# A change to a kernel

A Trainium2 kernel in raw Bass. Each change is traced through the code before it is run; then its result is given, and at the end why.

## The inputs

From the reference program:

~~~python
kernel_name = 'mk_adaln_d1_jaxref_r8_0e6775'
~~~

The reference program's inputs, by name, type and shape:

~~~text
L0_attn_x: float32 [4, 512, 128]
L0_attn_Wq: float32 [128, 128]
L0_attn_bq: float32 [128]
L0_attn_Wk: float32 [128, 32]
L0_attn_bk: float32 [32]
L0_attn_Wv: float32 [128, 32]
L0_attn_bv: float32 [32]
L0_attn_Wo: float32 [128, 128]
L0_attn_bo: float32 [128]
L0_ffn_W_in: float32 [2040, 128]
L0_ffn_b_in: float32 [2040]
L0_ffn_W_out: float32 [128, 2040]
L0_c: float32 [4, 128]
L0_wmod: float32 [128, 768]
~~~

## The kernel

This version passes the check below. Parts that the changes do not touch are left out, as marked.

~~~python
from contextlib import ExitStack
import concourse.bass as bass
from concourse import mybir
F32 = mybir.dt.float32
F32R = mybir.dt.float32r
BF16 = mybir.dt.bfloat16
ALU = mybir.AluOpType
ACT = mybir.ActivationFunctionType
AX = mybir.AxisListType
P = 128
D = 128
B, S = 4, 512
NT = S // P
G, HG, DH = 4, 4, 8
NH = G * HG
CONTEXT = 64
QB = 32
NQ = S // QB
WIN = CONTEXT + QB
PAD = CONTEXT
SCALE = DH ** -0.5
EPS = 1e-5
PAR, DEPTH = 8, 7
INNER = 2 ** DEPTH - 1
NODES = 2 ** (DEPTH + 1) - 1
BIG = 2.0 ** 80
RUNS = (3, 2, 1)
MASK_ROW = sum(RUNS) * DH
SHIFT_ROW = MASK_ROW + QB
SCORE_ROWS = 96
PHASES = 3
VW = G * DH
PV_ROWS = 2 * VW
QUAD = 4
NQUAD = NQ // QUAD
LN1_T, LN2_T, Q_PROJ, K_PROJ, V_PROJ, ROWS = range(6)
MAX_T = ROWS + NQ
COLS = MAX_T + 1
def col_step(b):
    return COLS + b + max(0, b // QUAD - 1)
def out_step(t):
    return COLS + min((t + 2) * QUAD, NQ) + t
STEPS = out_step(NT - 1) + 1
SPLIT = {Q_PROJ: 1, K_PROJ: 2, MAX_T: 3}
assert STEPS % 2 == 0
def reads(bank, step):
    return sum(n % 2 == bank and n not in SPLIT for n in range(step))
NP = 3
EXPS_AFTER = 6
ROW_TURNS = range(3, 6)
GATES = 6
LN1_STEPS = 2 * NT + 1
LN2_STEPS = 3
assert QUAD * QB == P and NQUAD == NT
def rows_of_turn(s):
    n, s = len(ROW_TURNS), s - ROW_TURNS[0]
    return list(range(NQ * s // n, NQ * (s + 1) // n)) if 0 <= s < n else []
def block_program(nc, x, wq, bq, wk, bk, wv, bv, wo, bo, w_in, b_in, w_out, c_t, wmod,
                  q_const, k_const, tree_in, ident_in, out):
    with ExitStack() as ctx:
        def sb(name, shape, dt=F32):
            return ctx.enter_context(nc.sbuf_tensor(name, shape, dt))
        def psum(name, shape):
            return ctx.enter_context(nc.psum_tensor(name, shape, F32))
        def sem(name):
            return ctx.enter_context(nc.semaphore(name))
# ... lines 67 to 73 left out
        c_sb, wmod_sb = sb("c_sb", [P, B]), sb("wmod_sb", [P, 6 * D])
        w_in_hi, w_out_hi = (sb(f"{n}_hi", [P, 2 * PAR, P], F32R) for n in ("w_in", "w_out"))
        w_in_lo, w_out_lo = (sb(f"{n}_lo", [P, 2 * PAR, P], F32R) for n in ("w_in", "w_out"))
        tree = sb("tree", [P, 2, P], BF16)
        ident = sb("ident", [P, P])
        silu_c = sb("silu_c", [P, B])
# ... lines 80 to 84 left out
        x_sb = sb("x_sb", [P, NT, D])
# ... lines 86 to 100 left out
        v_win = sb("v_win", [WIN, NQ, G * (2 * VW + DH)])
# ... lines 102 to 114 left out
        acts_hi, acts_lo = sb("acts_hi", [P, 2, 2, S], F32R), sb("acts_lo", [P, 2, 2, S], F32R)
# ... lines 116 to 119 left out
        inner_bank = [psum(f"inner_bank{i}", [P, 512]) for i in range(2)]
        leaf_bank = [psum(f"leaf_bank{i}", [P, 512]) for i in range(2)]
        sum_bank = psum("sum_bank", [P, 512])
        small_loaded, consts_loaded = sem("small_loaded"), sem("consts_loaded")
        attn_w_loaded, mlp_w_loaded = sem("attn_w_loaded"), sem("mlp_w_loaded")
        filled_once = sem("filled_once")
        filled_by_pool = sem("filled_by_pool")
        silu_c_ready, mod_ready = sem("silu_c_ready"), sem("mod_ready")
        gb_steps, gate_steps = sem("gb_steps"), sem("gate_steps")
        x_loaded, xb_ready = sem("x_loaded"), sem("xb_ready")
        ln1_steps, rstd1_ready, xn1_ready = sem("ln1_steps"), sem("rstd1_ready"), sem("xn1_ready")
        ln2_steps, rstd2_ready, xn2_ready = sem("ln2_steps"), sem("rstd2_ready"), sem("xn2_ready")
        bank_filled = sem("bank_filled")
# ... lines 133 to 138 left out
        v_ones, v_ready = sem("v_ones"), sem("v_ready")
# ... lines 140 to 142 left out
        w_split, acts_hi_ready, acts_lo_ready = sem("w_split"), sem("acts_hi_ready"), sem("acts_lo_ready")
        x1_kept_ready = sem("x1_kept_ready")
        logits_done, decided_ready = sem("logits_done"), sem("decided_ready")
        masked, acts_ready, summed = sem("masked"), sem("acts_ready"), sem("summed")
        y_t_ready, y_turned = sem("y_t_ready"), sem("y_turned")
        y_ready, y_stored = sem("y_ready"), sem("y_stored")
        STACK_DMAS = 16 * len(RUNS)
        N_SMALL, N_CONST, N_ATTN_W, N_MLP_W = 16 * 3, 16 * 2, 16 * 8, 16 * 4
        def wait(eng, s, per, n, k):
            k = max(k, 0)
            if isinstance(n, int) and n * per + k == 0:
                return
            eng.wait_ge(s, n * per + k)
        def wait_read(eng, a, step):
            if step in SPLIT:
                wait(eng, rest_ready, len(SPLIT), a, SPLIT[step])
            else:
                wait(eng, bank_read[step % 2], reads(step % 2, STEPS), a, reads(step % 2, step + 1))
        def wait_free(eng, a, step):
            if step >= 2:
                wait_read(eng, a, step - 2)
            else:
                wait(eng, bank_read[step % 2], reads(step % 2, STEPS), a, 0)
        def wait_filled(eng, a, step):
            wait(eng, bank_filled, STEPS, a, step + 1)
        def ln2_at(a):
            return (B, LN1_T) if isinstance(a, int) and a == B - 1 else (a + 1, LN2_T)
        def col(n):
            return bass.ds(n, 1) if not isinstance(n, int) else slice(n, n + 1)
        x_tiles = x.rearrange("b (t p) d -> b p t d", p=P)
        out_tiles = out.rearrange("b (t p) d -> b p t d", p=P)
        def by_head(ap, rows, h, blocks):
            return ap[rows, :].rearrange("p (b h q) -> p b h q", h=HG, q=QB)[:, 0:blocks, h, :]
        v_groups = v_win[:, :, :].rearrange("p b (g c) -> p b g c", g=G)
        block = ctx.enter_context(nc.Block())
        @block.sync
        def _(sp):
            sp.dma_start(c_sb[:, :], c_t).then_inc(small_loaded, 16)
            sp.dma_start(wmod_sb[:, :], wmod).then_inc(small_loaded, 16)
            sp.dma_start(ident[:, :], ident_in).then_inc(small_loaded, 16)
            sp.dma_start(wq_sb[:, :], wq).then_inc(attn_w_loaded, 16)
            sp.dma_start(bq_sb[:, :], bq).then_inc(attn_w_loaded, 16)
            sp.dma_start(wk_sb[:, :], wk).then_inc(attn_w_loaded, 16)
            sp.dma_start(bk_sb[:, :], bk).then_inc(attn_w_loaded, 16)
            sp.dma_start(wv_sb[:, :], wv).then_inc(attn_w_loaded, 16)
            sp.dma_start(bv_sb[:, :], bv).then_inc(attn_w_loaded, 16)
            sp.dma_start(wo_sb[:, :], wo).then_inc(attn_w_loaded, 16)
            sp.dma_start(bo_sb[:, :], bo).then_inc(attn_w_loaded, 16)
            sp.dma_start(tree[:, :, :], tree_in.bitcast(BF16)).then_inc(mlp_w_loaded, 16)
            def stack_q_and_k(a, before):
                if before is not None:
                    wait_filled(sp, before, col_step(NQ - 1))
                row = MASK_ROW
                for run, k_part, ready, n in ((1, k_third, third_ready, 2), (2, k_second, second_ready, 2),
                                              (3, k_first, first_ready, 2)):
                    row -= run * DH
                    if run == 1:
                        wait(sp, first_placed, HG, a, HG)
                    else:
                        wait(sp, later_placed, 2 * HG, a, (run - 1) * HG)
                    sp.dma_start(q_stack[row:row + run * DH, :, :, :].rearrange("p g b c -> p g (b c)"),
                                 q_part[0:run * VW, :, :, :].rearrange("p b h q -> p (b h q)"))\
                        .then_inc(q_stacked, 16)
                    wait(sp, ready, (len(SPLIT) if run == 3 else 2), a, n)
                    sp.dma_start(k_stack[row:row + run * DH, 0, :, PAD:], k_part[0:run * VW, :])\
                        .then_inc(k_stacked, 16)
            def stack_max(a):
                wait(sp, first_ready, len(SPLIT), a, len(SPLIT))
                wait(sp, rest_ready, len(SPLIT), a, len(SPLIT))
                sp.dma_start(q_stack[SHIFT_ROW:SHIFT_ROW + 2, :, :, :].rearrange("p g b c -> p (g b) c"),
                             max_part[:, :]).then_inc(shift_loaded, 16)
            sp.wait_ge(consts_loaded, N_CONST)
            stack_q_and_k(0, None)
            stack_max(0)
            stack_q_and_k(1, 0)
            with sp.Fori(0, B - 2) as i:
                stack_max(i + 1)
                stack_q_and_k(i + 2, i + 1)
            stack_max(B - 1)
        @block.gpsimd
        def _(pool):
            def load_x(n, a):
                if a is not None:
                    wait(pool, xn1_ready, 1, a, 1)
                    wait(pool, xb_ready, 1, a, 1)
                pool.dma_start(x_sb[:, :, :], x_tiles[n]).then_inc(x_loaded, 16)
            def store(f):
                wait(pool, y_ready, 1, f, 1)
                pool.dma_start(out_tiles[f], y[:, :, :]).then_inc(y_stored, 16)
                wait(pool, y_stored, 16, f, 1 * 16)
            def inverse_deviations(a):
                wait(pool, ln1_steps, LN1_STEPS, a, LN1_STEPS)
                pool.tensor_tensor(rstd[:, 0, :], var_eps[:, 0, :], minus_half[:, :], ALU.pow)\
                    .then_inc(rstd1_ready, 1)
            def inverse_deviations_2(a):
                for t in range(NT):
                    wait(pool, ln2_steps, NT * LN2_STEPS, a, (t + 1) * LN2_STEPS)
                    pool.tensor_tensor(rstd[:, 1, t:t + 1], var_eps[:, 1, t:t + 1], minus_half[:, t:t + 1],
                                       ALU.pow).then_inc(rstd2_ready, 1)
            def acts_low_parts(f, trees):
                for t in trees:
                    for n in range(2):
                        wait(pool, acts_ready, 2 * PAR, f, 2 * t + n + 1)
                        pool.tensor_tensor(acts_lo[:, t % 2, n, :], acts[:, t % 2, n, :],
                                           acts_hi[:, t % 2, n, :].bitcast(F32), ALU.subtract)\
                            .then_inc(acts_lo_ready, 1)
            load_x(0, None)
            pool.memset(minus_half[:, :], -0.5).then_inc(filled_by_pool, 1)
            pool.wait_ge(filled_by_pool, 1)
            inverse_deviations(0)
            load_x(1, 0)
            inverse_deviations(1)
            inverse_deviations_2(0)
            with pool.Fori(0, B - 2) as i:
                load_x(i + 2, i + 1)
                acts_low_parts(i, range(EXPS_AFTER))
                inverse_deviations(i + 2)
                inverse_deviations_2(i + 1)
                acts_low_parts(i, range(EXPS_AFTER, PAR))
                store(i)
            acts_low_parts(B - 2, range(EXPS_AFTER))
            inverse_deviations_2(B - 1)
            acts_low_parts(B - 2, range(EXPS_AFTER, PAR))
            store(B - 2)
            acts_low_parts(B - 1, range(PAR))
            store(B - 1)
        @block.scalar
        def _(act):
            act.dma_start(q_stack[MASK_ROW:, :, :, :].rearrange("p g b c -> p g (b c)"),
                          q_const.bitcast(BF16).rearrange("p (g c) -> p g c", g=1).to_broadcast([SCORE_ROWS - MASK_ROW, G, HG * S]))\
                .then_inc(consts_loaded, 16)
            act.dma_start(k_stack[MASK_ROW:, :, :, :].rearrange("p f g c -> p (f g) c"), k_const.bitcast(BF16))\
                .then_inc(consts_loaded, 16)
            act.dma_start(w_in_sb[:, :, :], w_in).then_inc(mlp_w_loaded, 16)
            act.dma_start(w_out_sb[:, :, :], w_out).then_inc(mlp_w_loaded, 16)
            act.dma_start(b_in_sb[:, :], b_in).then_inc(mlp_w_loaded, 16)
            act.wait_ge(small_loaded, N_SMALL)
            nc.scalar.activation(silu_c[:, :], c_sb[:, :], ACT.Silu).then_inc(silu_c_ready, 1)
            def first_h(a):
                if isinstance(a, int) and a == 0:
                    wait_read(act, 0, LN2_T)
                wait_filled(act, a, LN1_T)
                nc.scalar.activation(h1[:, PAD:], turn_bank[LN1_T % 2][:, :], ACT.Identity,
                                     bias=mod[:, 0, col(a)], scale=mod[:, 1, col(a)])\
                    .then_inc(bank_read[LN1_T % 2], 1)
            def first_parts(a):
                wait(act, q_stacked, STACK_DMAS, a, 0)
                wait(act, k_stacked, STACK_DMAS, a, 0)
                wait_filled(act, a, Q_PROJ)
                nc.scalar.activation(q_first[:, :], turn_bank[Q_PROJ % 2][:, :], ACT.Identity,
                                     bias=bq_sb[:, :]).then_inc(first_ready, 1)
                wait_filled(act, a, K_PROJ)
                nc.scalar.activation(k_first[:, :], turn_bank[K_PROJ % 2][:, :], ACT.Identity,
                                     bias=bk_sb[:, :]).then_inc(first_ready, 1)
                wait(act, first_ready, len(SPLIT), a, 1)
                for h in range(HG):
                    nc.scalar.activation(q_part[0:VW, :, h, :],
                                         q_first[h * VW:(h + 1) * VW, :].rearrange("p (b q) -> p b q", q=QB),
                                         ACT.Identity).then_inc(first_placed, 1)
            def round_max(a):
                wait_filled(act, a, MAX_T)
                wait(act, shift_loaded, 16, a, 0)
                nc.scalar.activation(max_part[0:G * NQ, :], turn_bank[MAX_T % 2][0:G * NQ, 0:P],
                                     ACT.Identity).then_inc(first_ready, 1)
            def exps(a):
                for b in range(NQ):
                    step = col_step(b)
                    wait_filled(act, a, step)
                    wait(act, pv_done, NQ, a, b - NP + 1)
                    nc.scalar.activation(probs[:, b % NP, :], turn_bank[step % 2][0:WIN, :], ACT.Exp,
                                         scale=SCALE).then_inc(bank_read[step % 2], 1)
                    if b % QUAD == 0 and b > 0:
                        sums(a, b // QUAD - 1)
                sums(a, NQUAD - 1)
            def sums(a, n):
                wait(act, pv_done, NQ, a, (n + 1) * QUAD)
                top = (n % 2) * PV_ROWS + VW
                for h in range(HG):
                    ins = nc.scalar.activation(
                        den[h * VW:(h + 1) * VW, n * P:(n + 1) * P].rearrange("p (b q) -> p b q", q=QB),
                        by_head(pv_bank, slice(top, top + VW), h, QUAD), ACT.Identity)
                ins.then_inc(den_ready, 1)
            def second_h(a):
                at, step = ln2_at(a)
                wait_filled(act, at, step)
                wait(act, logits_done, 2 * PAR, a, 0)
                for h, done in ((h2_hi, h2_hi_ready), (h2, bank_read[step % 2])):
                    nc.scalar.activation(h[:, :], turn_bank[step % 2][:, :], ACT.Identity,
                                         bias=mod[:, 2, col(a)], scale=mod[:, 3, col(a)]).then_inc(done, 1)
            def silus(t, f):
                for n, bank in enumerate((inner_bank, leaf_bank)):
                    wait(act, masked, 2 * PAR, f, 2 * t + n + 1)
                    if t >= 2:
                        wait(act, summed, PAR, f, t - 1)
                    for act_of, done in ((acts_hi, acts_hi_ready), (acts, acts_ready)):
                        nc.scalar.activation(act_of[:, t % 2, n, :], bank[t % 2][:, :], ACT.Silu,
                                             bias=b_in_sb[:, 2 * t + n:2 * t + n + 1]).then_inc(done, 1)
            def iteration(i, a, after):
                for t in range(EXPS_AFTER - 1):
                    silus(t, i)
                round_max(a)
                silus(EXPS_AFTER - 1, i)
                exps(a)
                silus(EXPS_AFTER, i)
                if after is not None:
                    first_h(after)
                silus(EXPS_AFTER + 1, i)
                second_h(a)
                if after is not None:
                    first_parts(after)
            first_h(0)
            act.wait_ge(attn_w_loaded, N_ATTN_W)
            first_parts(0)
            round_max(0)
            exps(0)
            first_h(1)
            second_h(0)
            first_parts(1)
            act.wait_ge(mlp_w_loaded, N_MLP_W)
            with act.Fori(0, B - 2) as i:
                iteration(i, i + 1, i + 2)
# ... lines 364 to 367 left out
        def _(dve):
            dve.memset(h1[:, 0:PAD], 0.0)
            dve.memset(neg_max[:, G * NQ:], 0.0)
            dve.memset(k_stack[0:MASK_ROW, :, :, 0:PAD], 0.0).then_inc(filled_once, 1)
            def fill_v():
                dve.memset(v_win[:, :, :], 0.0).then_inc(v_ones, 1)
                dve.wait_ge(v_ones, 1)
                dve.memset(v_groups[:, :, :, VW:VW + DH], 1.0).then_inc(v_ones, 1)
            def token_stats(a):
                wait(dve, x_loaded, 16, a, 16)
                for t in range(NT):
                    dve.bn_stats(stats[:, 0, t, :], x_sb[:, t, :]).then_inc(ln1_steps, 1)
                wait(dve, ln1_steps, LN1_STEPS, a, NT)
            def token_moments(a):
                for t in range(NT):
                    dve.bn_aggr(moments[:, 0, t, :], stats[:, 0, t, :]).then_inc(ln1_steps, 1)
                wait(dve, ln1_steps, LN1_STEPS, a, 2 * NT)
                dve.tensor_scalar(var_eps[:, 0, :], moments[:, 0, :, 1], EPS, None, ALU.add)\
                    .then_inc(ln1_steps, 1)
            def normalized(n, t, src):
                return dve.tensor_scalar(xn[:, n, t, :], src[:, t, :], moments[:, n, t, 0:1],
                                         rstd[:, n, t:t + 1], ALU.subtract, ALU.mult)
            def normalize(a):
                wait(dve, rstd1_ready, 1, a, 1)
                for t in range(NT):
                    ins = normalized(0, t, x_sb)
                ins.then_inc(xn1_ready, 1)
            def attention_bias(a):
                if not (isinstance(a, int) and a == 0):
                    wait_read(dve, a - 1, out_step(NT - 1))
                dve.tensor_tensor(xb[:, :, :], x_sb[:, :, :],
                                  bo_ga[:, col(a), :].to_broadcast([P, NT, D]), ALU.add)\
                    .then_inc(xb_ready, 1)
            def split_parts(a):
                wait(dve, q_stacked, STACK_DMAS, a, 0)
                wait(dve, k_stacked, STACK_DMAS, a, 0)
                sides = ((turn_bank[Q_PROJ % 2], bq_sb, q_first, q_rest, q_second, q_third),
                         (turn_bank[K_PROJ % 2], bk_sb, k_first, k_rest, k_second, k_third))
                for n, (bank, bias, first, rest, second, third) in enumerate(sides):
                    wait(dve, first_ready, len(SPLIT), a, n + 1)
                    dve.scalar_tensor_tensor(out=rest[:, :], in0=bank[:, :], scalar=bias[:, :], in1=first[:, :],
                                             op0=ALU.add, op1=ALU.subtract).then_inc(rest_ready, 1)
                for n, (bank, bias, first, rest, second, third) in enumerate(sides):
                    wait(dve, rest_ready, len(SPLIT), a, n + 1)
                    dve.tensor_copy(second[:, :], rest[:, :]).then_inc(second_ready, 1)
                for n, (bank, bias, first, rest, second, third) in enumerate(sides):
                    wait(dve, second_ready, 2, a, n + 1)
                    dve.tensor_tensor(third[:, :], rest[:, :], second[:, :], ALU.subtract).then_inc(third_ready, 1)
            def place_heads(a):
                for n, part in ((1, q_second), (2, q_third)):
                    if n == 2:
                        wait(dve, third_ready, 2, a, 1)
                    for h in range(HG):
                        dve.tensor_copy(q_part[n * VW:(n + 1) * VW, :, h, :],
                                        part[h * VW:(h + 1) * VW, :].rearrange("p (b q) -> p b q", q=QB))\
                            .then_inc(later_placed, 1)
            def phases(a):
                wait(dve, k_stacked, STACK_DMAS, a, STACK_DMAS)
                for n in range(1, PHASES):
                    dve.tensor_copy(k_stack[0:MASK_ROW, n, :, PAD:], k_stack[0:MASK_ROW, 0, :, PAD:])\
                        .then_inc(phases_ready, 1)
            def values(a):
                wait_filled(dve, a, V_PROJ)
                dve.tensor_tensor(
                    v_groups[:, :, :, 0:DH],
                    turn_bank[V_PROJ % 2][0:WIN, :].rearrange("p (b g d) -> p b g d", g=G, d=DH),
                    bv_sb[:, None, :].rearrange("p o (g d) -> p o g d", g=G)
                    .to_broadcast([WIN, NQ, G, DH]), ALU.add).then_inc(bank_read[V_PROJ % 2], 1)
            def row_max(a, b):
                wait_filled(dve, a, ROWS + b)
                dve.tensor_reduce(neg_max[:, b:G * NQ:NQ],
                                  turn_bank[(ROWS + b) % 2][:, 0:G * WIN].rearrange("p (g k) -> p g k", g=G),
                                  AX.X, ALU.max, negate=True).then_inc(bank_read[(ROWS + b) % 2], 1)
            def max_low_part(a):
                wait_filled(dve, a, MAX_T)
                wait(dve, first_ready, len(SPLIT), a, SPLIT[MAX_T])
                wait(dve, shift_loaded, 16, a, 0)
                dve.tensor_tensor(max_part[G * NQ:, :], turn_bank[MAX_T % 2][0:G * NQ, 0:P],
                                  max_part[0:G * NQ, :], ALU.subtract).then_inc(rest_ready, 1)
# ... lines 447 to 454 left out
            def divide(a, n):
                own = slice(n * P, (n + 1) * P)
                wait(dve, den_ready, NQUAD, a, n + 1)
                dve.reciprocal(inv_den[:, own], den[:, own]).then_inc(inv_ready, 1)
                wait(dve, pv_ready, NQUAD, a, n + 1)
                wait(dve, inv_ready, NQUAD, a, n + 1)
                dve.tensor_tensor(attn[:, own], pv[:, own], inv_den[:, own], ALU.mult).then_inc(attn_ready, 1)
            def first_residual(a, t):
                step = out_step(t)
                wait_filled(dve, a, step)
                if t == 0:
                    wait(dve, xb_ready, 1, a, 1)
                    wait(dve, x1_kept_ready, 1, a, 0)
                dve.tensor_tensor(x1[:, t, :], turn_bank[step % 2][:, 0:D], xb[:, t, :], ALU.add)\
                    .then_inc(bank_read[step % 2], 1)
                wait_read(dve, a, step)
                dve.bn_stats(stats[:, 1, t, :], x1[:, t, :]).then_inc(ln2_steps, 1)
                wait(dve, ln2_steps, NT * LN2_STEPS, a, t * LN2_STEPS + 1)
            def tile_moments(a, t):
                dve.bn_aggr(moments[:, 1, t, :], stats[:, 1, t, :]).then_inc(ln2_steps, 1)
                wait(dve, ln2_steps, NT * LN2_STEPS, a, t * LN2_STEPS + 2)
                dve.tensor_scalar(var_eps[:, 1, t:t + 1], moments[:, 1, t, 1:2], EPS, None, ALU.add)\
                    .then_inc(ln2_steps, 1)
            def normalize_2(a, t):
                wait(dve, rstd2_ready, NT, a, t + 1)
                normalized(1, t, x1).then_inc(xn2_ready, 1)
            def outputs(a, after):
                if after is not None:
                    token_stats(after)
                for t in range(NT):
                    products(a, t)
                    divide(a, t)
                    if t == 0 and after is not None:
                        token_moments(after)
                    first_residual(a, t)
                    if t > 0:
                        normalize_2(a, t - 1)
                    elif after is not None:
                        normalize(after)
                    tile_moments(a, t)
            def h2_low_part(a):
                wait_read(dve, *ln2_at(a))
                dve.tensor_tensor(h2_lo[:, :], h2[:, :], h2_hi[:, :].bitcast(F32), ALU.subtract)\
                    .then_inc(h2_lo_ready, 1)
            def keep_x1(a):
                dve.tensor_copy(x1_kept[:, :, :], x1[:, :, :]).then_inc(x1_kept_ready, 1)
            def decisions(t, f):
                wait(dve, logits_done, 2 * PAR, f, 2 * t + 1)
                if t >= 2:
                    wait(dve, masked, 2 * PAR, f, 2 * t - 2)
                dve.tensor_scalar(decided[:, t % 2, :], inner_bank[t % 2][:, :],
                                  b_in_sb[:, 2 * t:2 * t + 1], 0.0, ALU.add, ALU.is_gt)\
                    .then_inc(decided_ready, 1)
            def scale_sum(f):
                wait(dve, summed, PAR, f, PAR)
                dve.tensor_scalar(y_t[:, :], sum_bank[:, :], mod[:, 4, col(f)], None, ALU.mult)\
                    .then_inc(y_t_ready, 1)
            def second_residual(f):
                wait(dve, y_turned, 1, f, 1)
                wait(dve, x1_kept_ready, 1, f, 1)
                if isinstance(f, int):
                    wait(dve, y_stored, 16, f, 0)
                dve.tensor_tensor(y[:, :, :], sum_bank[:, :].rearrange("p (t d) -> p t d", d=D),
                                  x1_kept[:, :, :], ALU.add).then_inc(y_ready, 1)
# ... lines 519 to 528 left out
            def gates():
                wait_filled(dve, 0, LN2_T)
                m = turn_bank[LN2_T % 2][:, 0:5 * B].rearrange("p (j b) -> p j b", b=B)
                dve.tensor_copy(mod[:, 0:5:2, :], m[:, 0:5:2, :])
                dve.tensor_scalar(mod[:, 1:4:2, :], m[:, 1:4:2, :], 1.0, None, ALU.add)\
                    .then_inc(bank_read[LN2_T % 2], 1)
                wait_read(dve, 0, LN2_T)
                signed_size(gb_sign[:, :], gb_size[:, :], mod[:, 4, :], mod[:, 4, :], gb_steps, 0)
            def output_gates():
                dve.wait_ge(mod_ready, 1)
                m = sum_bank[:, :].rearrange("p (b d) -> p b d", d=D)
                signed_size(gate_sign[:, :, :], gate_size[:, :, :], ga[:, :, :], m, gate_steps, 0)
                dve.wait_ge(gate_steps, 4)
                dve.wait_ge(attn_w_loaded, N_ATTN_W)
                for src, dst in ((wo_sb, wo_ga), (bo_sb, bo_ga)):
                    dve.tensor_tensor(dst[:, :, :], src[:, None, :].to_broadcast([P, B, D]), ga[:, :, :],
                                      ALU.mult).then_inc(gate_steps, 1)
            def after_outputs(i, a, after):
                if i is not None:
                    decisions(EXPS_AFTER + 1, i)
                normalize_2(a, NT - 1)
                if after is not None:
                    attention_bias(after)
                h2_low_part(a)
                if after is not None:
                    split_parts(after)
                if i is not None:
                    scale_sum(i)
                if after is not None:
                    place_heads(after)
                    values(after)
                if i is not None:
                    second_residual(i)
                    wait(dve, y_ready, 1, i, 1)
                keep_x1(a)
            def iteration(i, a, after):
                for t in range(EXPS_AFTER + 1):
                    decisions(t, i)
                    if t == ROW_TURNS[0] - 1:
                        phases(a)
                    for b in rows_of_turn(t):
                        row_max(a, b)
                    if t == ROW_TURNS[-1]:
                        max_low_part(a)
                outputs(a, after)
                after_outputs(i, a, after)
            token_stats(0)
            token_moments(0)
            normalize(0)
            gates()
            fill_v()
            dve.wait_ge(attn_w_loaded, N_ATTN_W)
            split_parts(0)
            place_heads(0)
            dve.wait_ge(v_ones, 2)
            values(0)
            output_gates()
            dve.wait_ge(gate_steps, GATES)
            attention_bias(0)
            phases(0)
# ... lines 589 to 594 left out
            for n, (w, hi, lo) in enumerate(((w_in_sb, w_in_hi, w_in_lo), (w_out_sb, w_out_hi, w_out_lo))):
                dve.wait_ge(w_hi_ready, n + 1)
                dve.tensor_tensor(lo[:, :, :], w[:, :, :], hi[:, :, :].bitcast(F32), ALU.subtract)\
                    .then_inc(w_split, 1)
            outputs(0, 1)
            after_outputs(None, 0, 1)
            with dve.Fori(0, B - 2) as i:
                iteration(i, i + 1, i + 2)
            iteration(B - 2, B - 1, None)
            for t in range(PAR):
                decisions(t, B - 1)
            scale_sum(B - 1)
            second_residual(B - 1)
        @block.tensor
        def _(pe):
            def modulation():
                pe.wait_ge(silu_c_ready, 1)
                for j, part in enumerate((0, 1, 3, 4, 5)):
                    ins = pe.matmul(turn_bank[LN2_T % 2][:, j * B:(j + 1) * B],
                                    wmod_sb[:, part * D:(part + 1) * D],
                                    silu_c[:, :], start=True, stop=True)
                ins.then_inc(bank_filled, 1)
            def output_gate():
                for b in range(B):
                    ins = pe.matmul(sum_bank[:, b * D:(b + 1) * D], silu_c[:, b:b + 1].to_broadcast([P, P]),
                                    wmod_sb[:, 2 * D:3 * D], start=True, stop=True)
                ins.then_inc(mod_ready, 1)
            def turn_xn(n, at, step):
                wait_free(pe, at, step)
                for t in range(NT):
                    ins = pe.transpose(turn_bank[step % 2][:, t * P:(t + 1) * P], xn[:, n, t, :], ident[:, :])
                ins.then_inc(bank_filled, 1)
            def turn_first(a):
                wait(pe, xn1_ready, 1, a, 1)
                turn_xn(0, a, LN1_T)
            def turn_second(a):
                wait(pe, xn2_ready, NT, a, NT)
                turn_xn(1, *ln2_at(a))
            def project_q_and_k(a):
                wait_read(pe, a, LN1_T)
                wait_free(pe, a, Q_PROJ)
                pe.matmul(turn_bank[Q_PROJ % 2][:, :], wq_sb[:, :], h1[:, PAD:], start=True, stop=True)\
                    .then_inc(bank_filled, 1)
                wait_free(pe, a, K_PROJ)
                pe.matmul(turn_bank[K_PROJ % 2][:, :], wk_sb[:, :], h1[:, PAD:], start=True, stop=True)\
                    .then_inc(bank_filled, 1)
            def project_v(a):
                wait_free(pe, a, V_PROJ)
                for b in range(NQ):
                    ins = pe.matmul(turn_bank[V_PROJ % 2][0:WIN, b * VW:(b + 1) * VW],
                                    h1[:, b * QB:b * QB + WIN], wv_sb[:, :], start=True, stop=True)
                ins.then_inc(bank_filled, 1)
            def q_block(g, b, rows):
                return q_stack[0:rows, g, b, :]
            def k_window(g, b, rows):
                return k_stack[0:rows, b % PHASES, g, b * QB:b * QB + WIN]
# ... lines 651 to 661 left out
            def turn_max(a):
                wait_read(pe, a, MAX_T - 2)
                wait_read(pe, a, MAX_T - 1)
                pe.transpose(turn_bank[MAX_T % 2][:, 0:P], neg_max[:, :], ident[:, :])\
                    .then_inc(bank_filled, 1)
# ... lines 667 to 693 left out
            def attend(a):
                score_cols(a, 0)
                for b in range(1, NQ):
                    score_cols(a, b)
                    times_v(a, b - 1)
                    if b % QUAD == QUAD - 1 and b > QUAD:
                        project_out(a, b // QUAD - 1)
                times_v(a, NQ - 1)
            def project_out(a, t):
                step = out_step(t)
                wait(pe, attn_ready, NQUAD, a, t + 1)
                wait_free(pe, a, step)
                pe.matmul(turn_bank[step % 2][:, 0:D], attn[:, t * P:(t + 1) * P], wo_ga[:, col(a), :],
                          start=True, stop=True).then_inc(bank_filled, 1)
            def logits(t, n, f):
                if t + n == 0:
                    wait_read(pe, *ln2_at(f))
                    wait(pe, h2_lo_ready, 1, f, 1)
                if t >= 2:
                    wait(pe, acts_ready, 2 * PAR, f, 2 * (t - 2) + n + 1)
                into = (inner_bank, leaf_bank)[n][t % 2][:, :]
                for k, (w, h) in enumerate(((w_in_hi, h2_hi), (w_in_hi, h2_lo), (w_in_lo, h2_hi))):
                    ins = pe.matmul(into, w[:, 2 * t + n, :], h[:, :], start=(k == 0), stop=False,
                                    skip_group_check=True)
                ins.then_inc(logits_done, 1)
            def mask(t, n, f):
                if n == 0:
                    wait(pe, decided_ready, PAR, f, t + 1)
                pe.matmul((inner_bank, leaf_bank)[n][t % 2][:, :], tree[:, n, :], decided[:, t % 2, :],
                          start=False, stop=True, skip_group_check=True).then_inc(masked, 1)
            def sum_nodes(t, n, f):
                wait(pe, acts_hi_ready, 2 * PAR, f, 2 * t + n + 1)
                products = ((w_out_hi, acts_hi), (w_out_lo, acts_hi), (w_out_hi, acts_lo))
                for k, (w, h) in enumerate(products):
                    if h is acts_lo:
                        wait(pe, acts_lo_ready, 2 * PAR, f, 2 * t + n + 1)
                    ins = pe.matmul(sum_bank[:, :], w[:, 2 * t + n, :], h[:, t % 2, n, :],
                                    start=(t + n + k == 0), stop=(t == PAR - 1 and n == 1 and k == 2))
                if n == 1:
                    ins.then_inc(summed, 1)
            def turn_sum(f):
                wait(pe, y_t_ready, 1, f, 1)
                for t in range(NT):
                    ins = pe.transpose(sum_bank[:, t * P:(t + 1) * P], y_t[:, t * P:(t + 1) * P], ident[:, :])
                ins.then_inc(y_turned, 1)
            def tree_turn(s, f, a=None):
                rows = rows_of_turn(s) if a is not None else []
                for part, t in ((logits, s), (mask, s - 1), (sum_nodes, s - 2)):
                    for n in range(2):
                        if 0 <= t < PAR:
                            part(t, n, f)
                        if rows:
                            score_rows(a, rows.pop(0))
            def after_attend(i, a, after):
                def trees(part, t):
                    if i is not None:
                        part(t, 0, i)
                        part(t, 1, i)
                last = PAR - 1
                trees(mask, last - 1)
                trees(sum_nodes, last - 2)
                project_out(a, NT - 1)
                trees(logits, last)
                if after is not None:
                    turn_first(after)
                trees(mask, last)
                turn_second(a)
                trees(sum_nodes, last - 1)
                if after is not None:
                    project_q_and_k(after)
                trees(sum_nodes, last)
                if after is not None:
                    project_v(after)
                if i is not None:
                    turn_sum(i)
            def iteration(i, a, after):
                for s in range(EXPS_AFTER + 1):
                    tree_turn(s, i, a)
                    if s == ROW_TURNS[-1]:
                        turn_max(a)
                attend(a)
                after_attend(i, a, after)
            pe.wait_ge(small_loaded, N_SMALL)
            turn_first(0)
            modulation()
            pe.wait_ge(attn_w_loaded, N_ATTN_W)
            project_q_and_k(0)
            project_v(0)
            output_gate()
            pe.wait_ge(consts_loaded, N_CONST)
            pe.wait_ge(filled_once, 1)
            for b in range(NQ):
                score_rows(0, b)
            turn_max(0)
            pe.wait_ge(gate_steps, GATES)
            attend(0)
            after_attend(None, 0, 1)
            pe.wait_ge(mlp_w_loaded, N_MLP_W)
            pe.wait_ge(w_split, 2)
            with pe.Fori(0, B - 2) as i:
                iteration(i, i + 1, i + 2)
            iteration(B - 2, B - 1, None)
            for s in range(PAR + 2):
                tree_turn(s, B - 1)
            turn_sum(B - 1)
def as_bf16(constants):
    import numpy as np
    return (constants.view(np.uint32) >> 16).astype(np.uint16)
# ... lines 802 to 827 left out
def kernel(L0_attn_x, L0_attn_Wq, L0_attn_bq, L0_attn_Wk, L0_attn_bk, L0_attn_Wv, L0_attn_bv, L0_attn_Wo,
# ... lines 829 to 844 left out
    wk = np.tile(np.asarray(L0_attn_Wk).reshape(D, G, DH).transpose(0, 2, 1).reshape(D, VW), (1, P // VW))
    bk = np.tile(np.asarray(L0_attn_bk).reshape(G, DH).T.reshape(VW, 1), (P // VW, 1))
# ... lines 847 to 860 left out
    args = [nc.dram_tensor(f"in_{n}", a.shape, mybir.dt.from_np(a.dtype), kind="ExternalInput").ap()
            for n, a in arrays.items()]
    out = nc.dram_tensor("out", (B, S, D), F32, kind="ExternalOutput").ap()
# ... lines 864 to 867 left out
~~~

## The check

Each version is built for the chip and then run in the instruction-level simulator with its race detector on. The run must end, and the outputs must be finite and agree with the reference within bounds. A version can fail by a data race, a semaphore race, a deadlock, NaN or inf, wrong values, a read of memory that it has not written, or a refusal by the build. The simulator fills memory that was never written with NaN and refuses most reads of bytes that still belong to an earlier tile.

## Change 1, to the kernel above

~~~diff
--- before.py
+++ after.py
@@ -46,8 +46,8 @@
 def reads(bank, step):
     return sum(n % 2 == bank and n not in SPLIT for n in range(step))
 NP = 3
-EXPS_AFTER = 6
-ROW_TURNS = range(3, 6)
+LAST_TURN = 5
+ROW_TURNS = range(2, 5)
 GATES = 6
 LN1_STEPS = 2 * NT + 1
 LN2_STEPS = 3
@@ -126,7 +126,7 @@
         filled_by_pool = sem("filled_by_pool")
         silu_c_ready, mod_ready = sem("silu_c_ready"), sem("mod_ready")
         gb_steps, gate_steps = sem("gb_steps"), sem("gate_steps")
-        x_loaded, xb_ready = sem("x_loaded"), sem("xb_ready")
+        first_x_loaded, x_loaded, xb_ready = sem("first_x_loaded"), sem("x_loaded"), sem("xb_ready")
         ln1_steps, rstd1_ready, xn1_ready = sem("ln1_steps"), sem("rstd1_ready"), sem("xn1_ready")
         ln2_steps, rstd2_ready, xn2_ready = sem("ln2_steps"), sem("rstd2_ready"), sem("xn2_ready")
         bank_filled = sem("bank_filled")
@@ -222,9 +222,8 @@
         @block.gpsimd
         def _(pool):
             def load_x(n, a):
-                if a is not None:
-                    wait(pool, xn1_ready, 1, a, 1)
-                    wait(pool, xb_ready, 1, a, 1)
+                wait(pool, xn1_ready, NT, a, NT)
+                wait(pool, xb_ready, 1, a, 1)
                 pool.dma_start(x_sb[:, :, :], x_tiles[n]).then_inc(x_loaded, 16)
             def store(f):
                 wait(pool, y_ready, 1, f, 1)
@@ -246,7 +245,6 @@
                         pool.tensor_tensor(acts_lo[:, t % 2, n, :], acts[:, t % 2, n, :],
                                            acts_hi[:, t % 2, n, :].bitcast(F32), ALU.subtract)\
                             .then_inc(acts_lo_ready, 1)
-            load_x(0, None)
             pool.memset(minus_half[:, :], -0.5).then_inc(filled_by_pool, 1)
             pool.wait_ge(filled_by_pool, 1)
             inverse_deviations(0)
@@ -255,19 +253,23 @@
             inverse_deviations_2(0)
             with pool.Fori(0, B - 2) as i:
                 load_x(i + 2, i + 1)
-                acts_low_parts(i, range(EXPS_AFTER))
+                acts_low_parts(i, range(LAST_TURN + 1))
                 inverse_deviations(i + 2)
                 inverse_deviations_2(i + 1)
-                acts_low_parts(i, range(EXPS_AFTER, PAR))
+                acts_low_parts(i, range(LAST_TURN + 1, PAR))
                 store(i)
-            acts_low_parts(B - 2, range(EXPS_AFTER))
+            acts_low_parts(B - 2, range(LAST_TURN + 1))
             inverse_deviations_2(B - 1)
-            acts_low_parts(B - 2, range(EXPS_AFTER, PAR))
+            acts_low_parts(B - 2, range(LAST_TURN + 1, PAR))
             store(B - 2)
             acts_low_parts(B - 1, range(PAR))
             store(B - 1)
         @block.scalar
         def _(act):
+            act.dma_start(x_sb[:, :, :], x_tiles[0]).then_inc(first_x_loaded, 16)
+            act.wait_ge(small_loaded, N_SMALL)
+            nc.scalar.activation(silu_c[:, :], c_sb[:, :], ACT.Silu).then_inc(silu_c_ready, 1)
+            act.wait_ge(attn_w_loaded, N_ATTN_W)
             act.dma_start(q_stack[MASK_ROW:, :, :, :].rearrange("p g b c -> p g (b c)"),
                           q_const.bitcast(BF16).rearrange("p (g c) -> p g c", g=1).to_broadcast([SCORE_ROWS - MASK_ROW, G, HG * S]))\
                 .then_inc(consts_loaded, 16)
@@ -276,8 +278,6 @@
             act.dma_start(w_in_sb[:, :, :], w_in).then_inc(mlp_w_loaded, 16)
             act.dma_start(w_out_sb[:, :, :], w_out).then_inc(mlp_w_loaded, 16)
             act.dma_start(b_in_sb[:, :], b_in).then_inc(mlp_w_loaded, 16)
-            act.wait_ge(small_loaded, N_SMALL)
-            nc.scalar.activation(silu_c[:, :], c_sb[:, :], ACT.Silu).then_inc(silu_c_ready, 1)
             def first_h(a):
                 if isinstance(a, int) and a == 0:
                     wait_read(act, 0, LN2_T)
@@ -329,8 +329,9 @@
                 for h, done in ((h2_hi, h2_hi_ready), (h2, bank_read[step % 2])):
                     nc.scalar.activation(h[:, :], turn_bank[step % 2][:, :], ACT.Identity,
                                          bias=mod[:, 2, col(a)], scale=mod[:, 3, col(a)]).then_inc(done, 1)
-            def silus(t, f):
-                for n, bank in enumerate((inner_bank, leaf_bank)):
+            def silus(t, f, halves=(0, 1)):
+                for n in halves:
+                    bank = (inner_bank, leaf_bank)[n]
                     wait(act, masked, 2 * PAR, f, 2 * t + n + 1)
                     if t >= 2:
                         wait(act, summed, PAR, f, t - 1)
@@ -338,20 +339,20 @@
                         nc.scalar.activation(act_of[:, t % 2, n, :], bank[t % 2][:, :], ACT.Silu,
                                              bias=b_in_sb[:, 2 * t + n:2 * t + n + 1]).then_inc(done, 1)
             def iteration(i, a, after):
-                for t in range(EXPS_AFTER - 1):
+                for t in range(LAST_TURN):
                     silus(t, i)
                 round_max(a)
-                silus(EXPS_AFTER - 1, i)
+                silus(LAST_TURN, i)
                 exps(a)
-                silus(EXPS_AFTER, i)
+                silus(PAR - 2, i)
                 if after is not None:
                     first_h(after)
-                silus(EXPS_AFTER + 1, i)
+                silus(PAR - 1, i, [0])
                 second_h(a)
+                silus(PAR - 1, i, [1])
                 if after is not None:
                     first_parts(after)
             first_h(0)
-            act.wait_ge(attn_w_loaded, N_ATTN_W)
             first_parts(0)
             round_max(0)
             exps(0)
@@ -369,12 +370,16 @@
             dve.memset(h1[:, 0:PAD], 0.0)
             dve.memset(neg_max[:, G * NQ:], 0.0)
             dve.memset(k_stack[0:MASK_ROW, :, :, 0:PAD], 0.0).then_inc(filled_once, 1)
-            def fill_v():
-                dve.memset(v_win[:, :, :], 0.0).then_inc(v_ones, 1)
-                dve.wait_ge(v_ones, 1)
-                dve.memset(v_groups[:, :, :, VW:VW + DH], 1.0).then_inc(v_ones, 1)
+            def fill_v(half):
+                own = slice(half * NQ // 2, (half + 1) * NQ // 2)
+                dve.memset(v_win[:, own, :], 0.0).then_inc(v_ones, 1)
+                dve.wait_ge(v_ones, 2 * half + 1)
+                dve.memset(v_groups[:, own, :, VW:VW + DH], 1.0).then_inc(v_ones, 1)
             def token_stats(a):
-                wait(dve, x_loaded, 16, a, 16)
+                if isinstance(a, int) and a == 0:
+                    dve.wait_ge(first_x_loaded, 16)
+                else:
+                    wait(dve, x_loaded, 16, a - 1, 16)
                 for t in range(NT):
                     dve.bn_stats(stats[:, 0, t, :], x_sb[:, t, :]).then_inc(ln1_steps, 1)
                 wait(dve, ln1_steps, LN1_STEPS, a, NT)
@@ -387,11 +392,10 @@
             def normalized(n, t, src):
                 return dve.tensor_scalar(xn[:, n, t, :], src[:, t, :], moments[:, n, t, 0:1],
                                          rstd[:, n, t:t + 1], ALU.subtract, ALU.mult)
-            def normalize(a):
-                wait(dve, rstd1_ready, 1, a, 1)
-                for t in range(NT):
-                    ins = normalized(0, t, x_sb)
-                ins.then_inc(xn1_ready, 1)
+            def normalize(a, t):
+                if t == 0:
+                    wait(dve, rstd1_ready, 1, a, 1)
+                normalized(0, t, x_sb).then_inc(xn1_ready, 1)
             def attention_bias(a):
                 if not (isinstance(a, int) and a == 0):
                     wait_read(dve, a - 1, out_step(NT - 1))
@@ -489,8 +493,8 @@
                     first_residual(a, t)
                     if t > 0:
                         normalize_2(a, t - 1)
-                    elif after is not None:
-                        normalize(after)
+                    if after is not None:
+                        normalize(after, t)
                     tile_moments(a, t)
             def h2_low_part(a):
                 wait_read(dve, *ln2_at(a))
@@ -544,14 +548,14 @@
                     dve.tensor_tensor(dst[:, :, :], src[:, None, :].to_broadcast([P, B, D]), ga[:, :, :],
                                       ALU.mult).then_inc(gate_steps, 1)
             def after_outputs(i, a, after):
-                if i is not None:
-                    decisions(EXPS_AFTER + 1, i)
                 normalize_2(a, NT - 1)
                 if after is not None:
                     attention_bias(after)
                 h2_low_part(a)
+                decisions(0, a)
                 if after is not None:
                     split_parts(after)
+                decisions(1, a)
                 if i is not None:
                     scale_sum(i)
                 if after is not None:
@@ -562,27 +566,32 @@
                     wait(dve, y_ready, 1, i, 1)
                 keep_x1(a)
             def iteration(i, a, after):
-                for t in range(EXPS_AFTER + 1):
-                    decisions(t, i)
+                for t in range(LAST_TURN + 1):
+                    rows = rows_of_turn(t)
+                    for b in rows[:4]:
+                        row_max(a, b)
+                    decisions(t + 2, i)
+                    for b in rows[4:]:
+                        row_max(a, b)
                     if t == ROW_TURNS[0] - 1:
                         phases(a)
-                    for b in rows_of_turn(t):
-                        row_max(a, b)
                     if t == ROW_TURNS[-1]:
                         max_low_part(a)
                 outputs(a, after)
                 after_outputs(i, a, after)
+            fill_v(0)
             token_stats(0)
             token_moments(0)
-            normalize(0)
+            for t in range(NT):
+                normalize(0, t)
             gates()
-            fill_v()
             dve.wait_ge(attn_w_loaded, N_ATTN_W)
+            output_gates()
             split_parts(0)
             place_heads(0)
-            dve.wait_ge(v_ones, 2)
+            fill_v(1)
+            dve.wait_ge(v_ones, 4)
             values(0)
-            output_gates()
             dve.wait_ge(gate_steps, GATES)
             attention_bias(0)
             phases(0)
@@ -601,7 +610,7 @@
             with dve.Fori(0, B - 2) as i:
                 iteration(i, i + 1, i + 2)
             iteration(B - 2, B - 1, None)
-            for t in range(PAR):
+            for t in range(2, PAR):
                 decisions(t, B - 1)
             scale_sum(B - 1)
             second_residual(B - 1)
@@ -625,7 +634,7 @@
                     ins = pe.transpose(turn_bank[step % 2][:, t * P:(t + 1) * P], xn[:, n, t, :], ident[:, :])
                 ins.then_inc(bank_filled, 1)
             def turn_first(a):
-                wait(pe, xn1_ready, 1, a, 1)
+                wait(pe, xn1_ready, NT, a, NT)
                 turn_xn(0, a, LN1_T)
             def turn_second(a):
                 wait(pe, xn2_ready, NT, a, NT)
@@ -709,7 +718,9 @@
                 if t + n == 0:
                     wait_read(pe, *ln2_at(f))
                     wait(pe, h2_lo_ready, 1, f, 1)
-                if t >= 2:
+                if t < 2:
+                    wait(pe, acts_ready, 2 * PAR, f, 0)
+                else:
                     wait(pe, acts_ready, 2 * PAR, f, 2 * (t - 2) + n + 1)
                 into = (inner_bank, leaf_bank)[n][t % 2][:, :]
                 for k, (w, h) in enumerate(((w_in_hi, h2_hi), (w_in_hi, h2_lo), (w_in_lo, h2_hi))):
@@ -721,24 +732,30 @@
                     wait(pe, decided_ready, PAR, f, t + 1)
                 pe.matmul((inner_bank, leaf_bank)[n][t % 2][:, :], tree[:, n, :], decided[:, t % 2, :],
                           start=False, stop=True, skip_group_check=True).then_inc(masked, 1)
-            def sum_nodes(t, n, f):
-                wait(pe, acts_hi_ready, 2 * PAR, f, 2 * t + n + 1)
-                products = ((w_out_hi, acts_hi), (w_out_lo, acts_hi), (w_out_hi, acts_lo))
-                for k, (w, h) in enumerate(products):
-                    if h is acts_lo:
-                        wait(pe, acts_lo_ready, 2 * PAR, f, 2 * t + n + 1)
+            def sum_nodes(t, half, f):
+                products = [(n, w, h) for n in range(2)
+                            for w, h in ((w_out_hi, acts_hi), (w_out_lo, acts_hi))]
+                products += [(n, w_out_hi, acts_lo) for n in range(2)]
+                for k in ((0, 1), (2, 3, 4, 5))[half]:
+                    n, w, h = products[k]
+                    if w is w_out_hi:
+                        wait(pe, acts_hi_ready if h is acts_hi else acts_lo_ready, 2 * PAR, f, 2 * t + n + 1)
                     ins = pe.matmul(sum_bank[:, :], w[:, 2 * t + n, :], h[:, t % 2, n, :],
-                                    start=(t + n + k == 0), stop=(t == PAR - 1 and n == 1 and k == 2))
-                if n == 1:
+                                    start=(t + k == 0), stop=(t == PAR - 1 and k == 5))
+                if half == 1:
                     ins.then_inc(summed, 1)
             def turn_sum(f):
                 wait(pe, y_t_ready, 1, f, 1)
                 for t in range(NT):
                     ins = pe.transpose(sum_bank[:, t * P:(t + 1) * P], y_t[:, t * P:(t + 1) * P], ident[:, :])
                 ins.then_inc(y_turned, 1)
+            def first_logits(f):
+                for t in range(2):
+                    for n in range(2):
+                        logits(t, n, f)
             def tree_turn(s, f, a=None):
                 rows = rows_of_turn(s) if a is not None else []
-                for part, t in ((logits, s), (mask, s - 1), (sum_nodes, s - 2)):
+                for part, t in ((mask, s), (sum_nodes, s - 1), (logits, s + 2)):
                     for n in range(2):
                         if 0 <= t < PAR:
                             part(t, n, f)
@@ -753,21 +770,21 @@
                 trees(mask, last - 1)
                 trees(sum_nodes, last - 2)
                 project_out(a, NT - 1)
-                trees(logits, last)
                 if after is not None:
                     turn_first(after)
                 trees(mask, last)
+                trees(sum_nodes, last - 1)
                 turn_second(a)
-                trees(sum_nodes, last - 1)
                 if after is not None:
                     project_q_and_k(after)
+                first_logits(a)
                 trees(sum_nodes, last)
                 if after is not None:
                     project_v(after)
                 if i is not None:
                     turn_sum(i)
             def iteration(i, a, after):
-                for s in range(EXPS_AFTER + 1):
+                for s in range(LAST_TURN + 1):
                     tree_turn(s, i, a)
                     if s == ROW_TURNS[-1]:
                         turn_max(a)
@@ -776,10 +793,10 @@
             pe.wait_ge(small_loaded, N_SMALL)
             turn_first(0)
             modulation()
+            output_gate()
             pe.wait_ge(attn_w_loaded, N_ATTN_W)
             project_q_and_k(0)
             project_v(0)
-            output_gate()
             pe.wait_ge(consts_loaded, N_CONST)
             pe.wait_ge(filled_once, 1)
             for b in range(NQ):
@@ -787,13 +804,13 @@
             turn_max(0)
             pe.wait_ge(gate_steps, GATES)
             attend(0)
+            pe.wait_ge(w_split, 2)
             after_attend(None, 0, 1)
             pe.wait_ge(mlp_w_loaded, N_MLP_W)
-            pe.wait_ge(w_split, 2)
             with pe.Fori(0, B - 2) as i:
                 iteration(i, i + 1, i + 2)
             iteration(B - 2, B - 1, None)
-            for s in range(PAR + 2):
+            for s in range(PAR + 1):
                 tree_turn(s, B - 1)
             turn_sum(B - 1)
 def as_bf16(constants):
~~~

### Trace

1. The hunks, in the diff's order:
- Constants: `EXPS_AFTER = 6` becomes `LAST_TURN = 5`; `ROW_TURNS` moves from 3..5 to 2..4.
- A semaphore `first_x_loaded` is added.
- Pool: `load_x` loses its `None` case, `xn1_ready` counts NT per batch, the first load of `x_sb` leaves the queue, ranges are renamed.
- ACT prologue: loads `x_sb`, does the Silu of `c_sb`, waits `attn_w_loaded`, then issues the constant and MLP DMAs.
- ACT `silus` takes `halves`; `second_h` sits between the halves of tree 7.
- DVE: `fill_v` is halved (`v_win`, `v_ones`); `token_stats` waits a shifted count; `normalize` goes per tile.
- DVE `after_outputs`: loses `decisions(7, i)`, gains `decisions(0, a)` and `decisions(1, a)` ahead of `scale_sum(i)`; `iteration` does `decisions(t + 2, i)`.
- DVE prologue and tail: reordered, and the tail starts at decision 2.
- PE: `logits` waits `acts_ready` for t < 2; `sum_nodes` splits into six products in two halves over `sum_bank`; `first_logits` is added; `tree_turn` becomes mask(s), sum_nodes(s-1), logits(s+2); `after_attend`, the prologue and the tail are reordered.

2. x loads. The ACT DMA fills `x_sb` under `first_x_loaded`, and `token_stats(0)` waits for 16. Batch a waits `x_loaded` at 16(a-1)+16, so batch 1 waits 16 and batch 3 waits 48, matching three Pool loads. `load_x(1, 0)` waits `xn1_ready` 4 and `xb_ready` 1, and those are the last DVE reads of `x_sb`. `turn_first` uses the same NT count. Closed.

3. `fill_v`. Half 0 raises `v_ones` to 1 and then 2, waiting 1 between. Half 1 raises it to 3 and 4, waiting 3, which needs the memset of that half. `values(0)` follows `wait_ge(v_ones, 4)`. The slices are 0..7 and 8..15. Closed.

4. Prologue order. DVE `output_gates` waits `mod_ready`, raised by PE `output_gate`, which needs `silu_c_ready` and `wmod_sb` behind the `small_loaded` wait, and stands behind `turn_first(0)`, whose `xn1_ready` counts DVE raises before `output_gates`. `attn_w_loaded` comes from SP DMAs that wait on nothing. ACT issues the constants after it, and SP waits for `consts_loaded` only after issuing all the attention weights. No cycle.

5. First tree. `first_logits(0)` runs inside `after_attend(None, 0, 1)` and reads `w_in_hi` and `w_in_lo`; `pe.wait_ge(w_split, 2)` now precedes it, and DVE raises `w_split` before `outputs(0, 1)`, so PE is not blocked. `decisions(0, 0)` reads `b_in_sb` on DVE; the DVE lines just before the weight split are left out, so its load wait is not printed. `mask(0, 0)` reads `tree` after `wait_ge(mlp_w_loaded, N_MLP_W)`. Nothing printed fails here.

6. Tree counts in one trip. `first_logits` gives logits 0, 1; turns 0..5 give masks 0..5, sums 0..4, logits 2..7; `after_attend` gives mask 6, sum 5, mask 7, sum 6, `first_logits(a)`, sum 7. The DVE decisions are 0, 1 ahead and 2..7 in the loop. Totals are 16 for `logits_done`, 8 for `decided_ready`, 16 for `masked`, 8 for `summed`. The tail gives masks 0..7 and sums 0..7 over nine turns. All agree.

7. Can inner and leaf banks be overwritten too early? logits(s+2) reuses the bank of tree s and waits `acts_ready` 2s+n+1, after mask(s) on PE. For t < 2 of batch a it waits 16a, which is every silu of the previous tree. `decided` slots: decision t+2 waits `masked` 2t+2; decisions 0 and 1 wait `logits_done`, which follows `acts_ready` 16a and so every earlier mask. Closed.

8. Does `silus(7, i, [1])` after `second_h` form a cycle? `second_h` needs `turn_second`, preceded on PE by sum 6, which needs silus 6 and Pool low parts 6. `first_logits(a)` needs half [1], whose mask 7 is already issued. `decisions(7, i)` is done in DVE turn 5. `h2_lo_ready` is raised before `decisions(0, a)`. `second_h` waits `logits_done` 16a, reached in turn 5. No cycle.

9. Is `sum_bank` free when the next tree starts its sum? Its last reader is DVE `second_residual(i)`: `dve.tensor_tensor(y[:, :, :], sum_bank[:, :]...`. Its next writer is `sum_nodes(0, 0, f)` with f = i+1, whose first matmul has `start=(t + k == 0)` true. In the old order, `decisions(0, f)` came in the next DVE trip, after `second_residual(i)` and `wait(dve, y_ready, 1, i, 1)`; `mask(0, f)` waited for it, and the silu and the sum followed.

10. The new order at i = 0, a = 1: DVE runs `decisions(0, 1)`, `split_parts(2)`, `decisions(1, 1)`, `scale_sum(0)`, `place_heads(2)`, `values(2)`, and only then `second_residual(0)`. So `decided_ready` reaches 10 before that read. PE issues `turn_sum(0)`, then in trip i = 1: `mask(0, 1)` (waits 9), `logits(2, 1)` (waits `acts_ready` 17 and 18), `mask(1, 1)` (waits 10), `sum_nodes(0, 0, 1)`.

11. What does that last call wait for? Products 0 and 1 are `(w_out_hi, acts_hi)` and `(w_out_lo, acts_hi)`; the only wait is `acts_hi_ready` 17. ACT raises it in `silus(0, 1)`, which waits `masked` 17 after `first_parts(2)`. The waits of `first_parts` are the stacked counts, two bank fills and its own `first_ready`; none needs `second_residual(0)`.

12. Could another edge carry it? The Pool path does: `store(0)` waits `y_ready` before the low parts of tree 1. But `acts_lo_ready` is waited for only at products 4 and 5, in half 1. `rows_of_turn(0)` and `rows_of_turn(1)` are empty, so no score row stands between. `mask(2, 1)`, whose decision does follow `second_residual(0)`, is issued in turn 2, after the sum. `turn_sum(0)` waits `y_t_ready`, raised before the read. Nothing orders the PE write with the DVE read.

13. The window is real: after `scale_sum`, DVE has eight head copies and `values` before the read, while PE needs two masks, one tree's silus and two logits groups. The Trainium skill's PSUM page says a TensorE write beside a VectorE access to one bank and quadrant raises a collision, and `first_mm` overwrites the data. Here `sum_bank` is the same whole bank in both.

14. The rest: `load_x` and per-tile `normalize(after, t)` close as in step 2, since `rstd[:, 0, :]` is complete at t = 0. Row maxima at turns 2..4 precede `max_low_part` at turn 4 and `turn_max` at PE turn 4. The lines left out in `products`, `score_rows` and others do not touch the edge of steps 9 to 12.

15. Forecast: one fault stands, the unordered write of `sum_bank` by `sum_nodes(0, 0, 1)` against the read in `second_residual(0)`, repeated for later trees. No deadlock or semaphore fault was found before it. The race detector should report a data race on that PSUM bank.

Verdict before the run: it fails with a data race (chance of passing: 6 in 100).

### Result

The version failed with a data race.

~~~text
PsumBankConflict: PSUM bank conflict (core 0): PE WRITE(sum_bank) and the earlier DVE READ(sum_bank) both use PSUM bank 7, partitions 0-31, and nothing orders them: the earlier instruction is DVE instruction #251 and engine PE is only synchronized with DVE instructions through #241.
Prior Instruction I-1613 : DVE TensorTensor wait:S[x1_kept_ready]>=R[DVE_tmp_1254] out=[dt.float32@y_set:[[512, 128], [1, 512]]] in=[dt.float32@sum_bank_set:[[512, 128], [1, 512]], dt.float32@x1_kept_set:[[512, 128], [1, 512]]] op=AluOpType.add  update:S[y_ready]++1
Current Instruction I-2185 :  PE Matmult wait:S[acts_hi_ready]>=R[PE_tmp_2167] out=[dt.float32@sum_bank_set:[[512, 128], [1, 512]]] in=[dt.float32r@acts_hi_set:[[2048, 128], [1, 512]], dt.float32r@w_out_hi_set:[[2048, 128], [1, 128]]] start_tensor_calc=True stop_tensor_calc=False tile_size=(128, 128) tile_position=(0, 0) 
~~~

## Trying a fix

Steps 9 to 12 found this fault: DVE #251 is the TensorTensor of `second_residual`, PE's Matmult with `start_tensor_calc=True` is `sum_nodes(0, 0, f)`, and PE knows DVE only through #241. The first product must wait for f counts of `y_ready`; the early decisions can stay.

~~~diff
--- before.py
+++ after.py
@@ -737,4 +737,6 @@
                             for w, h in ((w_out_hi, acts_hi), (w_out_lo, acts_hi))]
                 products += [(n, w_out_hi, acts_lo) for n in range(2)]
+                if t + half == 0:
+                    wait(pe, y_ready, 1, f, 0)
                 for k in ((0, 1), (2, 3, 4, 5))[half]:
                     n, w, h = products[k]
~~~

`y_ready` reaches f when `second_residual(f - 1)` has read `sum_bank`. Its needs, `turn_sum(f - 1)`, `first_logits(f)` and `project_v`, stand earlier on PE, so the wait should close no cycle. The next increment needs this tree's sums, so it follows the wait. At f = 0 the count is zero, and in the tail it is 3. The remaining risk is a later fault that this conflict hid, perhaps in left-out lines. Chance of passing: 88 in 100.

The patched version passed the check.

The run confirms that the wait for f counts of `y_ready` removes the conflict and that the build, the values and every count hold in the simulator; the patched version was not run on a chip. The patch cures the fault with just the missing edge and keeps the early decisions. It gives up the overlap of the tree's first sum product with the preceding `second_residual`. Another place is `mask(0, 0, f)`, which would hold PE back sooner. No hunk was tested alone.

## Why change 1 failed

The rule comes from the message: when two engines use the same partitions of one PSUM bank, something must order the two accesses. Before the change, `decisions(0, f)` stood after the residual, and `mask(0, f)` waited for it. The wait for `acts_lo_ready` never protected the first write, since it came only at k = 2 there too; the split of `sum_nodes` did not open the gap. The Trainium skill's PSUM page makes such an overlap harmful on a chip where the timing lets PE arrive early.

The trace in hindsight. Steps 9 to 12 decided it and hold. The counts recompute: `decided_ready` 8 + 2 = 10, `acts_ready` 17 and 18, `acts_hi_ready` 17, eight head copies.

Step 14 rests on a guess where it says the lines left out "do not touch the edge"; the message bears it out for this pair. Step 5 left the load wait for `b_in_sb` open because its lines are not printed. The pass of the patched version settles that for the simulator, along with the deadlock questions of steps 4 and 8. The trace named no second fault, and the run showed none.

To carry over. When work for the next batch is hoisted ahead of the last read of a shared PSUM bank, list every wait the bank's next first writer passes and check that one still implies that read; a wait that sits behind the first write of an accumulation does not count.
